# A change to a kernel

A Trainium2 kernel in raw Bass. Each change is traced through the code before it is run; then its result is given, and at the end why.

## The inputs

From the reference program:

~~~python
kernel_name = 'mk_xattn_ffn_d1_seqx_r4_6feb5a'
~~~

The reference program's inputs, by name, type and shape:

~~~text
x: float32 [4, 1024, 256]
ctx_1024: float32 [4, 154, 256]
mask_SxS2_bk0: bool [1024, 154]
L0_xattn_Wq: float32 [256, 256]
L0_xattn_bq: float32 [256]
L0_xattn_Wk: float32 [256, 256]
L0_xattn_bk: float32 [256]
L0_xattn_Wv: float32 [256, 256]
L0_xattn_bv: float32 [256]
L0_ffn_gate_w: float32 [16, 256]
L0_ffn_w_gate: float32 [16, 256, 128]
L0_ffn_w_up: float32 [16, 256, 128]
L0_ffn_w_down: float32 [16, 128, 256]
L0_ffn_sw_gate: float32 [256, 128]
L0_ffn_sw_up: float32 [256, 128]
L0_ffn_sw_down: float32 [128, 256]
~~~

## The kernel

This version passes the check below. Parts that the changes do not touch are left out, as marked.

~~~python
from contextlib import ExitStack
import concourse.bass as bass
from concourse import mybir
ALU = mybir.AluOpType
ACT = mybir.ActivationFunctionType
AX_X = mybir.AxisListType.X
F32 = mybir.dt.float32
F32R = mybir.dt.float32r
U32 = mybir.dt.uint32
U8 = mybir.dt.uint8
P = 128
LN_EPS = 1e-5
NORM_EPS = 1e-12
MASKED = -3e38
HI, LO = 0, 1
# ... lines 16 to 25 left out
def xattn_moe_kernel(nc, x, ctx, mask, Wq, bq, Wk, bk, Wv, bv, gate_w, w_gate, w_up, w_down,
                     sw_gate, sw_up, sw_down, out):
    B, S, D = x.shape
    KEYS = ctx.shape[1]
    E, _, H = w_gate.shape
# ... lines 31 to 33 left out
    CHUNKS = B * S // TOK
    KD = D // P
    NE = E + 1
    TAIL = KEYS - P
    PAD = 32
    STACK = 3 * PAD
    KROW = P + PAD
    PAIRS = E // 2
# ... lines 42 to 45 left out
    REST = (B - 1) * KEYS
# ... lines 47 to 49 left out
    assert S == 2 * TOK and KD == 2 and H == P and 0 < TAIL < PAD and E % 4 == 0 and NE % 2 == 1 and B == 4
    assert REST <= 512 and 2 * E * TILES == P and B * PAD == P
    x_rows = x.rearrange("b s d -> (b s) d").rearrange("(c j p) d -> c p j d", p=P, j=TILES)
    c_rows = nc.dram_tensor("c_rows", [E, TOK], F32, kind="Internal").ap()
# ... lines 54 to 56 left out
    with ExitStack() as stack:
# ... lines 58 to 62 left out
        ident = sb("ident", [P, P])
# ... lines 64 to 67 left out
        Vtail = sb("Vtail", [STACK, B, D], F32R)
        vt = sb("vt", [B * PAD, 2, D], F32R)
        G = sb("G", [P, KD, 2 * E], F32R)
        hs = sb("hs", [P, 2, 2, TOK], F32R)
        A = sb("A", [P, B, KD, KEYS])
        brow = sb("brow", [P, B * KEYS])
        V = sb("V", [P, B, 2, D], F32R)
        bv_row = sb("bv_row", [1, D])
        bv_places = sb("bv_places", [1, B * PAD])
        keep = sb("keep", [P, S // P, KEYS])
# ... lines 78 to 83 left out
        keepb = sb("keepb", [P, TILES, KEYS])
        att = sb("att", [P, TILES, KROW])
        esum = att[:, :, KEYS]
# ... lines 87 to 89 left out
        route = sb("route", [P, 4, TILES, E])
# ... lines 91 to 96 left out
        zT = sb("zT", [TILES * 2 * E, D])
# ... lines 98 to 102 left out
        gsq = sb("gsq", [E, 4])
# ... lines 104 to 110 left out
        C0, C1 = D, 2 * D + B * D
        C2 = C1 + KD * B * KEYS
        gw_in = cb_flat[0:E, 0:D]
        ctx_main = cb_flat[:, C0:C0 + B * D].rearrange("p (b d) -> p b d", b=B)
        ctx_tail = cb_flat[:, C0 + B * D:C1]
        KT = cb_flat[:, C1:C2].rearrange("p (k c) -> p k c", k=KD)
        ctxT = cb_flat[:, C2:C2 + KD * B * KROW].rearrange("p (k b c) -> p k b c", k=KD, b=B)
        assert C2 + KD * B * KROW <= PLACES * 2 * TOK and C1 >= 2 * TOK - D
        wk_in = x2[:, 1, 0:KD, :]
        wv_in = x2[:, 1, KD:2 * KD, :]
# ... lines 121 to 124 left out
        ctxTt = hidden[:, 1, 1, 0:KD * B * PAD].rearrange("p (k c) -> p k c", k=KD)
        gw_n = zT[0:E, 0:D]
        mask_in = cT[:].bitcast(U8)[:, 0:S // P * KEYS].rearrange("p (t k) -> p t k", k=KEYS)
        def banks(name):
            return stack.enter_context(nc.psum_tensor(name, [P, 2, 512], F32))
        gate_ps, up_ps, y_ps, f_ps = (banks(n) for n in ("gate_ps", "up_ps", "y_ps", "f_ps"))
        (ctx0_loaded, ctx1_loaded, wk_loaded, wq_loaded, wv_loaded, bk_loaded, bq_loaded, gw_loaded, mask_loaded,
         bv_loaded, x_half, x_loaded, stored, c_stored, x_blocked, p_stored, p_moved, t_stored, t_moved) = (
            sem(n) for n in ("ctx0_loaded", "ctx1_loaded", "wk_loaded", "wq_loaded", "wv_loaded", "bk_loaded",
# ... lines 134 to 137 left out
        (consts_set, tail_zeroed, ctx_turned, ctxT_read, wq_turned, wq_summed, wq_mean, wqT_read, kt_made, kt_read, a_made, a_read,
         bq_spread, brow_made, brow_scaled, v_made, v_hi, v_lo, vt_made, vt0_split, vt_split, vt_loaded, gate_summed, gate_inv, gate_scaled,
         gate_turned, gate_split, keep_set, pads_set, bias_first, w_hi, w_lo_dve, w_lo_pool) = (
            sem(n) for n in ("consts_set", "tail_zeroed", "ctx_turned", "ctxT_read", "wq_turned", "wq_summed", "wq_mean", "wqT_read", "kt_made",
                             "kt_read", "a_made", "a_read", "bq_spread", "brow_made", "brow_scaled", "v_made",
                             "v_hi", "v_lo", "vt_made", "vt0_split", "vt_split", "vt_loaded", "gate_summed", "gate_inv", "gate_scaled", "gate_turned",
                             "gate_split", "keep_set", "pads_set", "bias_first", "w_hi", "w_lo_dve", "w_lo_pool"))
# ... lines 145 to 174 left out
        def y_of(c, j):
            if c == CHUNKS - 1 and j == TILES - 1:
                return f_ps[:, 0, 0:D]
            return y_ps[:, j // 2, (j % 2) * D:(j % 2 + 1) * D]
# ... lines 179 to 182 left out
        def _(sp):
# ... lines 184 to 224 left out
            def spread(c, pair):
                if pair >= PLACES:
                    sp.wait_ge(h_done, upto(c, NE, 2 * (pair - PLACES) + 3 + FREE))
                else:
# ... lines 229 to 238 left out
                    if c == 0 and pair == 2:
                        sp.wait_ge(v_made, B)
# ... lines 241 to 248 left out
                    sp.wait_ge(y_added, upto(CHUNKS - 1, 2, i + 1 + FREE))
                    sp.dma_start(out_rows[CHUNKS - 1, :, j0:j1, :], x2[:, 1, j0:j1, :]).then_inc(stored, 16)
            def move_v_tails():
                sp.wait_ge(vt_split, 2)
                for row, part in ((0, HI), (PAD, HI), (2 * PAD, LO)):
                    for b in range(1, B):
                        sp.dma_start(Vtail[row:row + PAD, b, :].bitcast(F32),
                                     vt[b * PAD:(b + 1) * PAD, part, :].bitcast(F32)) \
                            .then_inc(vt_loaded, 16)
            sp.sem_inc(stored, 16 * FREE)
            sp.dma_start(ctx_main[:, 0, :], ctx[0, 0:P, :]).then_inc(ctx0_loaded, 16)
            sp.wait_ge(tail_zeroed, 1)
            for b in range(B):
                sp.dma_start(ctx_tail[PAD * b:PAD * b + TAIL, :], ctx[b, P:KEYS, :]).then_inc(ctx0_loaded, 16)
            sp.dma_start(xin[:, 0:2, :], x_rows[0][:, 0:2, :]).then_inc(x_half, 16)
            sp.dma_start(xin[:, 2:4, :], x_rows[0][:, 2:4, :]).then_inc(x_loaded, 16)
            sp.dma_start(bk_col[:], bk.rearrange("(k p) -> p k", p=P), allow_slow_non_contiguous=True) \
                .then_inc(bk_loaded, 16)
# ... lines 267 to 275 stand in the diff
            load_stage(STAGES)
            load_x_blocks(1)
            load_stage(STAGES + 1)
            move_v_tails()
            load_x(1)
            load_stage(STAGES + 2)
            spread(0, 0)
            spread(0, 1)
            load_stage(STAGES + 3)
            spread(0, 2)
            spread(0, 3)
            load_stage(EARLY + 2)
            load_stage(EARLY + 3)
            spread(0, PLACES)
            load_stage(EARLY + 4)
            store_probs(1)
            load_stage(EARLY + 5)
            load_probs(1)
# ... lines 294 to 322 left out
        def _(pe):
            mm = nc.tensor.matmul
            turn = nc.tensor.transpose
            def three_pass(ps, pairs, first, last):
                for i, ((lh, ll), (rh, rl)) in enumerate(pairs):
                    mm(ps, lh, rh, start=first and i == 0, stop=False)
                    mm(ps, lh, rl, start=False, stop=False)
                    ins = mm(ps, ll, rh, start=False, stop=last and i == len(pairs) - 1)
                return ins
            def keep_warm():
                pe.wait_ge(consts_set, 1)
                for _ in range(WARM):
                    turn(up_ps[:, 0, 0:P], ident[:], ident[:])
            def turn_ctx_first():
                pe.wait_ge(ctx0_loaded, 16 * (1 + B))
                for k in range(KD):
                    turn(y_ps[:, 0, k * P:(k + 1) * P], ctx_main[:, 0, k * P:(k + 1) * P], ident[:])
                for k in range(KD):
                    ins = turn(y_ps[:, 0, (KD + k) * P:(KD + k + 1) * P], ctx_tail[:, k * P:(k + 1) * P], ident[:])
                ins.then_inc(ctx_turned, 1)
            def turn_wq():
                pe.wait_ge(wq_loaded, 16)
                for m in range(KD):
                    for k in range(KD):
                        ins = turn(gate_ps[:, 0, m * D + k * P:m * D + (k + 1) * P], wq_in[:, k, m * P:(m + 1) * P],
                                   ident[:])
                ins.then_inc(wq_turned, 1)
# ... lines 350 to 359 stand in the diff
                pe.wait_ge(ctxT_read, 2)
                for m in range(KD):
                    for k in range(KD):
# ... lines 363 to 377 stand in the diff
                for k in range(KD):
                    for m in range(KD):
                        ins = mm(gate_ps[:, 1, k * KEYS:(k + 1) * KEYS], wqT[:, m, k * P:(k + 1) * P],
                                 KT[:, m, 0:KEYS], start=m == 0, stop=m == KD - 1)
                ins.then_inc(a_made, 1)
            def keys_by_wq_rest(k):
                if k == 0:
                    pe.wait_ge(a_read, 1)
                else:
                    pe.wait_ge(brow_scaled, 2)
                for m in range(KD):
                    ins = mm((gate_ps, y_ps)[k][:, 1, 0:REST], wqT[:, m, k * P:(k + 1) * P], KT[:, m, KEYS:B * KEYS],
                             start=m == 0, stop=m == KD - 1)
                ins.then_inc(a_made, 1)
            def bias_row_first():
                pe.wait_ge(bq_spread, 1)
                pe.wait_ge(kt_read, 2)
                for m in range(KD):
                    ins = mm(up_ps[:, 1, 0:KEYS], bq_rep[:, m, :], KT[:, m, 0:KEYS], start=m == 0, stop=m == KD - 1)
                ins.then_inc(brow_made, 1)
            def bias_row_rest():
                pe.wait_ge(kt_read, 4)
                for m in range(KD):
                    ins = mm(y_ps[:, 1, 0:REST], bq_rep[:, m, :], KT[:, m, KEYS:B * KEYS], start=m == 0,
                             stop=m == KD - 1)
                ins.then_inc(brow_made, 1)
            def value_tails():
                pe.wait_ge(wv_loaded, 16)
                pe.wait_ge(ctxT_read, 3)
                for k in range(KD):
                    mm(y_ps[:, 0, D:2 * D], ctxTt[:, k, :], wv_in[:, k, :], start=k == 0, stop=False)
# ... lines 409 to 418 stand in the diff
                    pe.wait_ge(c_read, 1)
                for k in range(KD):
                    ins = mm(to, ctxT[:, k, b, 0:P], wv_in[:, k, :], start=k == 0, stop=k == KD - 1)
                ins.then_inc(v_made, 1)
# ... lines 423 to 429 stand in the diff
                    for j in js(q):
                        ins = turn(f_ps[:, q, k * HALF + (j % 2) * P:k * HALF + (j % 2 + 1) * P],
                                   src[:, j, k * P:(k + 1) * P], ident[:])
                ins.then_inc(turned, 1)
            def turn_x_first(q):
                pe.wait_ge((x_half, x_loaded)[q], 16)
                turn_half(xin, t1_turned, q)
            def turn_ln2_first(q):
                pe.wait_ge(ln2_done, q + 1)
                turn_half(xn, t2_turned, q)
            def scores(c, q):
                if c == 0:
                    pe.wait_ge(t1_read, q + 1)
                else:
                    pe.wait_ge(x_swapped, c)
                    if q == 0:
                        pe.wait_ge(z_summed, upto(c - 1, 1, 1))
                    else:
                        pe.wait_ge(c_read, upto(c - 1, 1, 1))
                if c == 1:
                    pe.wait_ge(v_lo, B - 1 + q)
                if c == 0 and q == 0:
                    pe.wait_ge(a_read, 1)
                if c == 2 and q == 0:
                    pe.wait_ge(a_read, 3)
                for j in js(q):
                    to = f_ps[:, q, (j % 2) * KEYS:(j % 2 + 1) * KEYS]
                    for k in range(KD):
                        ins = mm(to, xs[:, k, j * P:(j + 1) * P], A[:, c // 2, k, :], start=k == 0, stop=k == KD - 1)
                ins.then_inc(scored, 1)
            def turn_p_first(q):
                pe.wait_ge(exped, 2 * (q + 1))
                pe.wait_ge(pads_set, 1)
                for j in js(q):
                    turn(f_ps[:, q, (j % 2) * P:(j % 2 + 1) * P], att[:, j, 0:P], ident[:])
                for j in js(q):
                    ins = turn(f_ps[0:PAD, q, HALF + (j % 2) * P:HALF + (j % 2 + 1) * P], att[:, j, P:KROW], ident[:])
                ins.then_inc(p_turned, 1)
            def attend(c, q):
                pe.wait_ge(p_hi, of_probs(c, 6, 3, 3 * (q + 1) if c == 0 else 3))
                pe.wait_ge(p_lo, of_probs(c, 4, 2, 2 * (q + 1) if c == 0 else 2))
# ... lines 471 to 476 stand in the diff
                for j in js(q):
                    to = f_ps[:, q, (j % 2) * D:(j % 2 + 1) * D]
                    t = slice(j * P, (j + 1) * P)
                    three_pass(to, [((xT[:, par, HI, 0, t], xT[:, par, LO, 0, t]), (V[:, b, HI, :], V[:, b, LO, :]))],
                               first=True, last=False)
                    ins = mm(to, ptail[:, t], Vtail[:, b, :], start=False, stop=True)
                ins.then_inc(attended, 1)
            def logits(c):
                pe.wait_ge(t2_hi, upto(c, 2, 2))
                pe.wait_ge(t2_lo, upto(c, 2, 2))
                if c == 0:
                    pe.wait_ge(gate_split, 2)
                par = c % 2
                for k in range(KD):
                    mm(f_ps[0:2 * E, 0, :], G[:, k, :], xT[:, par, HI, k, :], start=k == 0, stop=False)
                for k in range(KD):
                    ins = mm(f_ps[0:E, 0, :], G[:, k, 0:E], xT[:, par, LO, k, :], start=False, stop=k == KD - 1)
                ins.then_inc(routed_z, 1)
            def turn_z(c):
                pe.wait_ge(z_read, upto(c, 1, 1))
                turn(f_ps[:, 0, 0:TILES * 2 * E], zT[:, 0:P], ident[:]).then_inc(z_turned, 1)
            def turn_c(c):
                pe.wait_ge(combined, upto(c, 1, 1))
                turn(f_ps[0:TILES * E, 1, 0:P], cw.rearrange("p j e -> p (j e)"), ident[:]).then_inc(c_turned, 1)
            def first_of(c, e, ps, col, free, done):
                i, par = slot(c, e), c % 2
                if e == 0:
                    pe.wait_ge(t2_hi, upto(c, 2, 2))
                    pe.wait_ge(t2_lo, upto(c, 2, 2))
                if c == 0:
                    pe.wait_ge(w_hi, e + 1)
# ... lines 508 to 513 stand in the diff
                ins = three_pass(ps[:, i, :], [((W[:, e, HI, col + k * H:col + (k + 1) * H],
                                                 W[:, e, LO, col + k * H:col + (k + 1) * H]),
                                                (xT[:, par, HI, k, :], xT[:, par, LO, k, :])) for k in range(KD)],
                                 first=True, last=True)
                ins.then_inc(done, 1)
            def gate(c, e):
                c, e = nxt(c, e)
                first_of(c, e, gate_ps, 0, silu_done, gate_done)
            def up(c, e):
                c, e = nxt(c, e)
                first_of(c, e, up_ps, UP0, prod_done, up_done)
            def down(c, e):
                i = slot(c, e)
                pe.wait_ge(h_hi, upto(c, NE, e + 1 + FREE))
                pe.wait_ge(h_lo, upto(c, NE, e + 1 + FREE))
                if e == 0:
                    pe.wait_ge(y_added, upto(c, 2, FREE))
                    if c == 0:
                        pe.wait_ge(v_lo, 2)
                        pe.wait_ge(a_read, 3)
                for j in range(TILES):
                    t = slice(j * P, (j + 1) * P)
                    alone = c == CHUNKS - 1 and j >= 2
                    ins = three_pass(y_of(c, j),
                                     [((hs[:, i, HI, t], hs[:, i, LO, t]),
                                       (W[:, e, HI, DN0:DN0 + D], W[:, e, LO, DN0:DN0 + D]))],
                                     first=e == 0 and (j % 2 == 0 or alone),
                                     last=e == NE - 1 and (j % 2 == 1 or alone))
                    if e == NE - 1 and (j == 1 or c == CHUNKS - 1 and j == 2):
                        ins.then_inc(y_half, 1)
                ins.then_inc(down_done, 1)
            def front(at, c):
                for part in due(PE_AT, "scores", at):
                    scores(c, part)
                for part in due(PE_AT, "attend", at):
                    attend(c, part)
                if due(PE_AT, "logits", at):
                    logits(c)
                if due(PE_AT, "turn_z", at):
                    turn_z(c)
                if due(PE_AT, "turn_c", at):
                    turn_c(c)
            pe.sem_inc(down_done, FREE)
            keep_warm()
            turn_wq()
            turn_ctx_first()
# ... lines 560 to 583 stand in the diff
            gate(0, 0)
            turn_z(0)
            keys_by_wq_rest(1)
            up(0, 0)
            gate(0, 1)
            up(0, 1)
            turn_c(0)
            values(2, f_ps[:, 0, 0:D])
            gate(0, 2)
            up(0, 2)
            values(3, f_ps[:, 1, 0:D])
            for c in range(CHUNKS):
                ahead = c + 1 < CHUNKS
                for s in range(NE):
                    if not ahead and s + AHEAD == NE - 1:
                        gate(c, NE - 1)
                        up(c, NE - 1)
                    down(c, s)
                    if ahead:
# ... lines 603 to 605 left out
                        up(c, s + AHEAD)
                    if c == 0 and s == 0:
                        gate(c, s + AHEAD + 1)
                        up(c, s + AHEAD + 1)
                    if ahead:
                        front(s + .5, c + 1)
        @block.scalar
        def _(act):
            af = nc.scalar.activation
            def load_weights():
                act.dma_start(wq_in, Wq.rearrange("(k p) e -> p k e", p=P)).then_inc(wq_loaded, 16)
                act.dma_start(wk_in, Wk.rearrange("(k p) e -> p k e", p=P)).then_inc(wk_loaded, 16)
            def read_ctx_first():
                act.wait_ge(ctx_turned, 1)
                af(ctxT[:, :, 0, 0:P], y_ps[:, 0, 0:D].rearrange("p (k c) -> p k c", k=KD), ACT.Copy) \
                    .then_inc(ctxT_read, 1)
                af(ctxT[:, :, :, P:KROW], y_ps[:, 0, D:2 * D].rearrange("p (k b c) -> p k b c", k=KD, b=B), ACT.Copy) \
                    .then_inc(ctxT_read, 1)
            def read_ctx_tails():
# ... lines 625 to 631 stand in the diff
                act.wait_ge(consts_set, 2)
                af(keep[:, t0:t1, :], mask_in[:, t0:t1, :], ACT.Identity, scale=-MASKED, bias=masked[:, 0:1]) \
                    .then_inc(keep_set, 1)
            def read_keys_first():
                act.wait_ge(bk_loaded, 16)
                act.wait_ge(kt_made, 1)
                for m in range(KD):
                    af(KT[:, m, 0:KEYS], y_ps[:, 1, m * KEYS:(m + 1) * KEYS], ACT.Identity, bias=bk_col[:, m:m + 1]) \
                        .then_inc(kt_read, 1)
            def read_keys_rest(m):
                act.wait_ge(kt_made, 2 + m)
                af(KT[:, m, KEYS:B * KEYS], (y_ps, up_ps)[m][:, 1, 0:REST], ACT.Identity, bias=bk_col[:, m:m + 1]) \
                    .then_inc(kt_read, 1)
            def read_a_first():
                act.wait_ge(a_made, 1)
                af(A[:, 0, :, :], gate_ps[:, 1, 0:KD * KEYS].rearrange("p (k q) -> p k q", k=KD), ACT.Copy,
                   scale=SCALE).then_inc(a_read, 1)
            def read_a_rest(k):
                act.wait_ge(a_made, 2 + k)
                af(A[:, 1:B, k, :], (gate_ps, y_ps)[k][:, 1, 0:REST].rearrange("p (b q) -> p b q", q=KEYS), ACT.Copy,
                   scale=SCALE).then_inc(a_read, 1)
            def bias_row_first():
                act.wait_ge(brow_made, 1)
                af(brow[:, 0:KEYS], up_ps[:, 1, 0:KEYS], ACT.Copy, scale=SCALE).then_inc(brow_scaled, 1)
            def bias_row_rest():
                act.wait_ge(brow_made, 2)
# ... lines 658 to 673 stand in the diff
                af(W[:, e, HI, :], stage[:, e % STAGES, :], ACT.Copy).then_inc(w_hi, 1)
            def read_t1_first(q):
                act.wait_ge(t1_turned, q + 1)
                af(xs[:, :, q * HALF:(q + 1) * HALF], f_ps[:, q, :].rearrange("p (k t) -> p k t", k=KD), ACT.Copy) \
                    .then_inc(t1_read, 1)
            def t2_hi_first(q):
                act.wait_ge(t2_turned, q + 1)
                af(xT[:, 0, HI, :, q * HALF:(q + 1) * HALF], f_ps[:, q, :].rearrange("p (k t) -> p k t", k=KD),
                   ACT.Copy).then_inc(t2_hi, 1)
            def write_t2_hi(c):
                act.wait_ge(t_moved, upto(c - 1, 16, 16))
                for k in range(KD):
                    af(xT[:, c % 2, HI, k, :], tT[:, k, :], ACT.Copy).then_inc(t2_hi, 1)
            def exps(c, q):
                act.wait_ge(maxed, upto(c, 2, q + 1))
                for j in js(q):
                    af(att[:, j, 0:KEYS], att[:, j, 0:KEYS], ACT.Exp, bias=nmax[:, j:j + 1],
                       accum_out=att[:, j, KEYS:KEYS + 1]).then_inc(exped, 1)
            def probs_hi_first(q):
                act.wait_ge(p_turned, q + 1)
                t = slice(q * HALF, (q + 1) * HALF)
                af(xT[:, 0, HI, 0, t], f_ps[:, q, 0:HALF], ACT.Copy).then_inc(p_hi, 1)
                af(ptail[0:PAD, t], f_ps[0:PAD, q, HALF:2 * HALF], ACT.Copy).then_inc(p_hi, 1)
                act.wait_ge(p_hi, 3 * q + 2)
                af(ptail[2 * PAD:STACK, t], ptail[0:PAD, t].bitcast(F32), ACT.Copy).then_inc(p_hi, 1)
            def write_probs_hi(c):
                act.wait_ge(p_moved, upto(c - 1, 32, 32))
                af(xT[:, c % 2, HI, 0, :], pT, ACT.Copy).then_inc(p_hi, 1)
                for row in (0, 2 * PAD):
                    af(ptail[row:row + PAD, :], pT_tail, ACT.Copy).then_inc(p_hi, 1)
            def read_z(c):
                act.wait_ge(routed_z, upto(c, 1, 1))
                for j in range(TILES):
                    ins = af(zT[j * 2 * E:(j + 1) * 2 * E, 0:P], f_ps[0:2 * E, 0, j * P:(j + 1) * P], ACT.Copy)
                ins.then_inc(z_read, 1)
            def tanh_scores(c):
                act.wait_ge(z_summed, upto(c, 1, 1))
                act.wait_ge(inv_norms, upto(c, 1, 1))
                for j in range(TILES):
                    ins = af(z[:, j, :], z[:, j, :], ACT.Tanh, scale=inorm[:, j:j + 1])
                ins.then_inc(tanh_z, 1)
            def combine_rows(c):
# ... lines 716 to 720 left out
                af(cT[0:TILES * E, 0:P], f_ps[0:TILES * E, 1, 0:P], ACT.Copy).then_inc(c_read, 1)
# ... lines 722 to 725 left out
                act.dma_start(c_rows.rearrange("e (j t) -> j e t", j=TILES), cT[0:TILES * E, 0:P]) \
                    .then_inc(c_stored, 16)
            def tanh_gate(c, e):
# ... lines 729 to 734 left out
                af(ew[:, i, :], gate_ps[:, i, :], ACT.Tanh, scale=0.5).then_inc(tanh_done, 1)
            def hidden_hi(c, e):
# ... lines 737 to 740 left out
                af(hs[:, i, HI, :], h[:, i, :], ACT.Copy).then_inc(h_hi, 1)
# ... lines 742 to 749 left out
                    read_z(c)
                if due(ACT_AT, "tanh_scores", at):
                    tanh_scores(c)
                if due(ACT_AT, "combine_rows", at):
                    combine_rows(c)
            act.sem_inc(h_hi, FREE)
            load_weights()
            read_ctx_first()
            read_t1_first(0)
            read_keys_first()
            write_keep(0, 2)
            read_t1_first(1)
            read_a_first()
            bias_row_first()
            write_keep(2, 4)
            read_ctx_tails()
            router_norms()
            split_hi(0)
            exps(0, 0)
# ... lines 769 to 789 stand in the diff
            tanh_gate(0, 0)
            read_a_rest(1)
            tanh_gate(0, 1)
            combine_rows(0)
            hidden_hi(0, 0)
            write_v_hi(2, f_ps[:, 0, 0:D])
            for c in range(CHUNKS):
                ahead = c + 1 < CHUNKS
                for s in range(NE):
                    if s + 2 < NE or ahead:
                        tanh_gate(c, s + 2)
                    if c == 0 and s == 0:
                        write_v_hi(3, f_ps[:, 1, 0:D])
                    if ahead:
                        front(s, c + 1)
                    if s + 1 < NE or ahead:
                        hidden_hi(c, s + 1)
                    if c == 0 and s + EARLY < NE:
                        split_hi(s + EARLY)
                    if ahead:
                        front(s + .5, c + 1)
        @block.vector
        def _(dve):
            V_ = nc.vector
            def spread_bq():
                dve.wait_ge(bq_loaded, 16)
                dve.wait_ge(consts_set, 1)
                for m in range(KD):
                    ins = V_.tensor_scalar(bq_rep[:, m, :], ident[:], 0.0, bq_col[:, m:m + 1], ALU.mult, ALU.add)
                ins.then_inc(bq_spread, 1)
            def write_v_lo(b, ps):
                dve.wait_ge(v_hi, b + 1)
                V_.tensor_tensor(V[:, b, LO, :], ps, V[:, b, HI, :].bitcast(F32), ALU.subtract).then_inc(v_lo, 1)
            def mean_wq():
                dve.wait_ge(wq_turned, 1)
                V_.tensor_reduce(wq_sum[:, 0:KD], gate_ps[:, 0, :].rearrange("p (m d) -> p m d", m=KD), AX_X, ALU.add) \
                    .then_inc(wq_summed, 1)
                dve.wait_ge(wq_summed, 1)
                V_.tensor_scalar(wq_sum[:, KD:2 * KD], wq_sum[:, 0:KD], -1.0 / D, None, ALU.mult).then_inc(wq_mean, 1)
            def write_wqT():
                dve.wait_ge(wq_mean, 1)
                for m in range(KD):
                    ins = V_.tensor_scalar(wqT[:, m, :], gate_ps[:, 0, m * D:(m + 1) * D], wq_sum[:, KD + m:KD + m + 1],
                                           None, ALU.add)
# ... lines 834 to 840 stand in the diff
                    ins = V_.tensor_scalar(Vtail[row:row + PAD, 0, :], y_ps[0:PAD, 0, D:2 * D], 1.0, None, ALU.mult)
                ins.then_inc(vt0_split, 1)
            def vt_lo_first():
                dve.wait_ge(vt0_split, 1)
                V_.tensor_tensor(Vtail[2 * PAD:STACK, 0, :], y_ps[0:PAD, 0, D:2 * D], Vtail[0:PAD, 0, :].bitcast(F32),
                                 ALU.subtract).then_inc(vt0_split, 1)
            def write_vt_lo():
                dve.wait_ge(vt_split, 1)
                V_.tensor_tensor(vt[:, LO, :], y_ps[:, 0, D:2 * D], vt[:, HI, :].bitcast(F32), ALU.subtract) \
                    .then_inc(vt_split, 1)
            def router_scaled():
                dve.wait_ge(gate_inv, 1)
# ... lines 853 to 859 stand in the diff
                dve.wait_ge(brow_scaled, 1)
                V_.tensor_tensor(keepb[:, 2 * q:2 * q + 2, :], keep[:, 2 * q:2 * q + 2, :],
                                 brow[:, 0:KEYS].unsqueeze(1).broadcast_to([P, 2, KEYS]), ALU.add) \
                    .then_inc(bias_first, 1)
            def split_lo(e):
                dve.wait_ge(w_hi, e + 1)
                V_.tensor_tensor(W[:, e, LO, :], stage[:, e % STAGES, :], W[:, e, HI, :].bitcast(F32),
                                 ALU.subtract).then_inc(w_lo_dve, 1)
            def ln_stats(src, first, done, c, q):
                for j in js(q):
                    ins = V_.bn_stats(stats[:, j, :], src[:, j, :])
                ins.then_inc(bn_step, 1)
                dve.wait_ge(bn_step, upto(c, 4, q + 1 if first else q + 3))
                for j in js(q):
                    ins = V_.bn_aggr(meanvar[:, j, :], stats[:, j, :])
                ins.then_inc(done, 1)
            def ln_scale(src, rstd_ready, done, c, q):
                dve.wait_ge(rstd_ready, upto(c, 2, q + 1))
                for j in js(q):
                    ins = V_.tensor_scalar(xn[:, j, :], src[:, j, :], meanvar[:, j, 0:1], rstd[:, j:j + 1],
                                           ALU.subtract, ALU.mult)
# ... lines 881 to 900 left out
            def t2_lo_first(q):
                dve.wait_ge(t2_hi, q + 1)
                t = slice(q * HALF, (q + 1) * HALF)
                V_.tensor_tensor(xT[:, 0, LO, :, t], f_ps[:, q, :].rearrange("p (k t) -> p k t", k=KD),
                                 xT[:, 0, HI, :, t].bitcast(F32), ALU.subtract).then_inc(t2_lo, 1)
            def write_t2_lo(c):
                for k in range(KD):
                    dve.wait_ge(t2_hi, upto(c, 2, k + 1))
                    V_.tensor_tensor(xT[:, c % 2, LO, k, :], tT[:, k, :], xT[:, c % 2, HI, k, :].bitcast(F32),
                                     ALU.subtract).then_inc(t2_lo, 1)
            def mask_and_max(c, q):
# ... lines 912 to 919 left out
                for j in js(q):
                    ins = V_.scalar_tensor_tensor(out=att[:, j, 0:KEYS], in0=f_ps[:, q, (j % 2) * KEYS:(j % 2 + 1) * KEYS],
                                                  scalar=rstd[:, j:j + 1], in1=keepb[:, j, :], op0=ALU.mult, op1=ALU.add)
                ins.then_inc(scaled, 1)
                dve.wait_ge(scaled, upto(c, 2, q + 1))
                V_.tensor_reduce(nmax[:, 2 * q:2 * q + 2], att[:, 2 * q:2 * q + 2, 0:KEYS], AX_X, ALU.max, negate=True) \
# ... lines 926 to 929 left out
            def write_probs_lo(c):
                dve.wait_ge(p_hi, of_probs(c, 6, 3, 3))
                V_.tensor_tensor(xT[:, c % 2, LO, 0, :], pT, xT[:, c % 2, HI, 0, :].bitcast(F32), ALU.subtract) \
# ... lines 933 to 935 left out
            def probs_lo_first(q):
                dve.wait_ge(p_hi, 3 * q + 2)
                t = slice(q * HALF, (q + 1) * HALF)
                V_.tensor_tensor(xT[:, 0, LO, 0, t], f_ps[:, q, 0:HALF], xT[:, 0, HI, 0, t].bitcast(F32),
# ... lines 940 to 942 left out
            def residual(c, q):
# ... lines 944 to 947 left out
                for j in js(q):
                    ins = V_.scalar_tensor_tensor(out=x2[:, c % 2, j, :], in0=f_ps[:, q, (j % 2) * D:(j % 2 + 1) * D],
                                                  scalar=rsum[:, j:j + 1], in1=xin[:, j, :],
                                                  op0=ALU.mult, op1=ALU.add)
# ... lines 952 to 957 left out
            def sum_logits(c):
                dve.wait_ge(z_turned, upto(c, 1, 1))
                V_.tensor_reduce(z, f_ps[:, 0, 0:TILES * 2 * E].rearrange("p (j t e) -> p j e t", j=TILES, t=2),
                                 AX_X, ALU.add).then_inc(z_summed, 1)
            def top_eight(c):
                dve.wait_ge(tanh_z, upto(c, 1, 1))
                V_.tensor_scalar(score, z, 0.5, 0.5, ALU.mult, ALU.add).then_inc(scores_set, 1)
# ... lines 965 to 972 left out
            def weights(c):
# ... lines 974 to 977 left out
                for j in range(TILES):
                    ins = V_.tensor_scalar(cw[:, j, :], cw[:, j, :], srec[:, j:j + 1], 0.5, ALU.mult, ALU.mult)
                ins.then_inc(combined, 1)
            def silu_up(c, e):
# ... lines 982 to 984 left out
                V_.scalar_tensor_tensor(out=ew[:, i, :], in0=ew[:, i, :], scalar=1.0, in1=gate_ps[:, i, :],
                                        op0=ALU.add, op1=ALU.mult).then_inc(silu_done, 1)
                dve.wait_ge(silu_done, upto(c, NE, e + 1 + FREE))
                dve.wait_ge(up_done, upto(c, NE, e + 1))
                V_.tensor_tensor(ew[:, i, :], ew[:, i, :], up_ps[:, i, :], ALU.mult).then_inc(prod_done, 1)
            def hidden_lo(c, e):
# ... lines 991 to 993 left out
                V_.tensor_tensor(hs[:, i, LO, :], h[:, i, :], hs[:, i, HI, :].bitcast(F32), ALU.subtract) \
                    .then_inc(h_lo, 1)
            def add_y_last():
                c = CHUNKS - 1
                for i, (j0, j1) in enumerate(((0, 2), (2, 3), (3, 4))):
# ... lines 999 to 1003 left out
                    V_.tensor_tensor(v, v, y_ps[:, 0, :] if i == 0 else y_of(c, j0), ALU.add).then_inc(y_added, 1)
            def add_y(c):
                for q in range(2):
# ... lines 1007 to 1011 left out
                    V_.tensor_tensor(v, v, y_ps[:, q, :], ALU.add).then_inc(y_added, 1)
# ... lines 1013 to 1033 left out
                if due(DVE_AT, "top_eight", at):
                    top_eight(c)
                if due(DVE_AT, "weights", at):
                    weights(c)
            def soon(at, c):
                for part in due(DVE_SOON, "ln1", at):
                    ln1(c, part)
                if due(DVE_SOON, "swap_x", at):
                    swap_x(c)
            for s_ in (silu_done, prod_done, h_lo):
                dve.sem_inc(s_, FREE)
            dve.sem_inc(y_added, FREE)
            mean_wq()
            write_wqT()
            ln1(0, 0)
            spread_bq()
            ln1(0, 1)
            add_bias_first(0)
            add_bias_first(1)
# ... lines 1053 to 1074 stand in the diff
            split_lo(3)
            sum_logits(0)
            top_eight(0)
            weights(0)
            silu_up(0, 0)
            silu_up(0, 1)
            hidden_lo(0, 0)
            write_v_lo(2, f_ps[:, 0, 0:D])
            swap_x(1)
            split_lo(4)
            ln1(1, 0)
            ln1(1, 1)
            for c in range(CHUNKS):
                ahead = c + 1 < CHUNKS
                for s in range(NE):
                    if s + 2 < NE or ahead:
                        silu_up(c, s + 2)
                    if c == 0 and s == 0:
                        write_v_lo(3, f_ps[:, 1, 0:D])
# ... lines 1094 to 1110 left out
        def _(pool):
            pg = nc.gpsimd
            def setup():
                pg.memset(ctx_tail, 0.0).then_inc(tail_zeroed, 1)
                pg.memset(ident[:], 0.0)
# ... lines 1116 to 1118 left out
                pg.affine_select(out=ident[:], in_=ident[:], compare_op=ALU.not_equal, fill=1.0, base=0,
                                 pattern=[[-1, P]], channel_multiplier=1).then_inc(consts_set, 1)
                pg.memset(masked[:], MASKED).then_inc(consts_set, 1)
                pg.memset(att[:, :, KEYS + 1:KROW], 0.0).then_inc(pads_set, 1)
                pg.memset(bv_places[:].rearrange("o (b r) -> o b r", r=PAD)[:, :, TAIL:TAIL + 1], 1.0).then_inc(pads_set, 1)
            def gate_norm():
                pool.wait_ge(gate_summed, 1)
                pg.tensor_scalar(gsq[:, 1:2], gsq[:, 0:1], 1.0, NORM_EPS ** 2, ALU.mult, ALU.max) \
                    .then_inc(pool_step, 1)
                pool.wait_ge(pool_step, 2)
                pg.tensor_tensor(gsq[:, 2:3], gsq[:, 1:2], minus_half[0:E, 0:1], ALU.pow).then_inc(gate_inv, 1)
            def split_lo(e):
                pool.wait_ge(w_hi, e + 1)
                pg.tensor_tensor(W[:, e, LO, :], stage[:, e % STAGES, :], W[:, e, HI, :].bitcast(F32),
                                 ALU.subtract).then_inc(w_lo_pool, 1)
            def inverse_std(stats_ready, done, first, c, q):
                pool.wait_ge(stats_ready, upto(c, 2, q + 1))
                j = slice(2 * q, 2 * q + 2)
                pg.tensor_scalar(var_eps[:, j], meanvar[:, j, 1], LN_EPS, 1.0, ALU.add, ALU.mult).then_inc(std_step, 1)
                pool.wait_ge(std_step, upto(c, 4, q + 1 if first else q + 3))
                pg.tensor_tensor(rstd[:, j], var_eps[:, j], minus_half[:, j], ALU.pow).then_inc(done, 1)
            def add_bias(c):
# ... lines 1141 to 1145 left out
                pg.tensor_tensor(keepb[:], keep[:, (c % 2) * TILES:(c % 2 + 1) * TILES, :],
                                 brow[:, c // 2 * KEYS:(c // 2 + 1) * KEYS].unsqueeze(1)
                                 .broadcast_to([P, TILES, KEYS]), ALU.add).then_inc(bias_added, 1)
# ... lines 1149 to 1152 left out
            def inverse_norm(c):
                pool.wait_ge(ln2_rstd, upto(c, 2, 2))
                pg.tensor_tensor(rsq, rstd, rstd, ALU.mult).then_inc(norm_step, 1)
                pool.wait_ge(norm_step, upto(c, 3, 1))
                pg.tensor_tensor(nsq, rsq, meanvar[:, :, 1], ALU.mult).then_inc(norm_step, 1)
                pool.wait_ge(norm_step, upto(c, 3, 2))
                pg.tensor_scalar(nsq, nsq, 4.0 * D, 4.0 * NORM_EPS ** 2, ALU.mult, ALU.max).then_inc(norm_step, 1)
# ... lines 1160 to 1163 left out
            def weighted(c, e):
# ... lines 1165 to 1169 left out
                if e == 0:
                    if c == 0:
                        pool.wait_ge(brow_made, 2)
                    pg.tensor_scalar(h[:, i, :], ew[:, i, :], 0.5, 1.0, ALU.mult, ALU.mult).then_inc(h_done, 1)
                else:
# ... lines 1175 to 1178 left out
                    pg.tensor_tensor(h[:, i, :], ew[:, i, :], cb[:, pair % PLACES, (e - 1) % 2, :], ALU.mult) \
# ... lines 1180 to 1235 left out
~~~

## The check

Each version is built for the chip and then run in the instruction-level simulator with its race detector on. The run must end, and the outputs must be finite and agree with the reference within bounds. A version can fail by a data race, a semaphore race, a deadlock, NaN or inf, wrong values, a read of memory that it has not written, or a refusal by the build. The simulator fills memory that was never written with NaN and refuses most reads of bytes that still belong to an earlier tile.

## Change 1, to the kernel above

~~~diff
--- before.py
+++ after.py
@@ -267,9 +267,9 @@
             sp.dma_start(bq_col[:], bq.rearrange("(k p) -> p k", p=P), allow_slow_non_contiguous=True) \
                 .then_inc(bq_loaded, 16)
             sp.dma_start(mask_in[:], mask.rearrange("(t p) k -> p t k", p=P)).then_inc(mask_loaded, 16)
+            sp.dma_start(wv_in, Wv.rearrange("(k p) e -> p k e", p=P)).then_inc(wv_loaded, 16)
             sp.dma_start(ctx_main[:, 1:B, :], ctx[1:B, 0:P, :].rearrange("b p d -> p b d")).then_inc(ctx1_loaded, 16)
             sp.dma_start(bv_row[:], bv.partition_broadcast(1)).then_inc(bv_loaded, 16)
-            sp.dma_start(wv_in, Wv.rearrange("(k p) e -> p k e", p=P)).then_inc(wv_loaded, 16)
             sp.dma_start(gw_in, gate_w).then_inc(gw_loaded, 16)
             for e in range(STAGES):
                 load_stage(e)
@@ -350,10 +350,11 @@
             def turn_ctx_rest(k):
                 if k == 0:
                     pe.wait_ge(ctx1_loaded, 16)
+                    pe.wait_ge(wqT_read, 1)
                 else:
-                    pe.wait_ge(wqT_read, 1)
+                    pe.wait_ge(kt_read, 2)
                 for b in range(1, B):
-                    ins = turn((up_ps, gate_ps)[k][:, 0, (b - 1) * P:b * P], ctx_main[:, b, k * P:(k + 1) * P], ident[:])
+                    ins = turn((gate_ps[:, 0], y_ps[:, 1])[k][:, (b - 1) * P:b * P], ctx_main[:, b, k * P:(k + 1) * P], ident[:])
                 ins.then_inc(ctx_turned, 1)
             def keys_first():
                 pe.wait_ge(wk_loaded, 16)
@@ -363,15 +364,15 @@
                         ins = mm(y_ps[:, 1, m * KEYS:(m + 1) * KEYS], wk_in[:, k, m * P:(m + 1) * P],
                                  ctxT[:, k, 0, 0:KEYS], start=k == 0, stop=k == KD - 1)
                 ins.then_inc(kt_made, 1)
-            def keys_rest(m):
+            def keys_rest(m, k):
                 if m == 0:
                     pe.wait_ge(ctxT_read, 5)
                 else:
                     pe.wait_ge(brow_scaled, 1)
-                for k in range(KD):
-                    ins = mm((y_ps, up_ps)[m][:, 1, 0:REST].rearrange("p (b c) -> p b c", c=KEYS),
-                             wk_in[:, k, m * P:(m + 1) * P], ctxT[:, k, 1:B, 0:KEYS], start=k == 0, stop=k == KD - 1)
-                ins.then_inc(kt_made, 1)
+                ins = mm((y_ps, up_ps)[m][:, 1, 0:REST].rearrange("p (b c) -> p b c", c=KEYS),
+                         wk_in[:, k, m * P:(m + 1) * P], ctxT[:, k, 1:B, 0:KEYS], start=k == 0, stop=k == KD - 1)
+                if k == KD - 1:
+                    ins.then_inc(kt_made, 1)
             def keys_by_wq_first():
                 pe.wait_ge(wqT_read, 1)
                 pe.wait_ge(kt_read, 2)
@@ -409,10 +410,15 @@
                 pe.wait_ge(bv_loaded, 16)
                 pe.wait_ge(pads_set, 2)
                 mm(y_ps[:, 0, D:2 * D], bv_places[:], bv_row[:], start=False, stop=True).then_inc(vt_made, 1)
+            def values_first(k):
+                if k == 0:
+                    pe.wait_ge(wv_loaded, 16)
+                ins = mm(up_ps[:, 0, 0:D], ctxT[:, k, 0, 0:P], wv_in[:, k, :], start=k == 0, stop=k == KD - 1)
+                if k == KD - 1:
+                    ins.then_inc(v_made, 1)
             def values(b, to):
                 if b == 1:
                     pe.wait_ge(v_lo, 1)
-                    pe.wait_ge(vt_split, 2)
                 elif b == 2:
                     pe.wait_ge(z_summed, 1)
                 elif b == 3:
@@ -423,7 +429,7 @@
             def turn_router():
                 pe.wait_ge(gate_scaled, 1)
                 for k in range(KD):
-                    ins = turn(up_ps[:, 0, k * E:(k + 1) * E], gw_n[:, k * P:(k + 1) * P], ident[0:E, 0:E])
+                    ins = turn(up_ps[:, 0, D + k * E:D + (k + 1) * E], gw_n[:, k * P:(k + 1) * P], ident[0:E, 0:E])
                 ins.then_inc(gate_turned, 1)
             def turn_half(src, turned, q):
                 for k in range(KD):
@@ -471,6 +477,8 @@
                 if c % 2 == 0:
                     pe.wait_ge(v_hi, c // 2 + 1)
                     pe.wait_ge(v_lo, c // 2 + 1)
+                if c == 0:
+                    pe.wait_ge(vt0_split, 2)
                 if c == 2:
                     pe.wait_ge(vt_loaded, 16 * 3 * (B - 1))
                 par, b = c % 2, c // 2
@@ -508,6 +516,7 @@
                     pe.wait_ge(*low_split(e))
                     if e == 0:
                         pe.wait_ge(gate_split, 2)
+                        pe.wait_ge(v_lo, 2)
                     if e == 1:
                         pe.wait_ge(a_read, 2)
                 pe.wait_ge(free, upto(c, NE, e - 1 + FREE))
@@ -560,24 +569,27 @@
             turn_x_first(0)
             keys_first()
             turn_x_first(1)
+            values_first(0)
             keys_by_wq_first()
             bias_row_first()
             scores(0, 0)
             scores(0, 1)
             turn_ctx_rest(0)
             turn_ctx_rest(1)
+            values_first(1)
             value_tails()
-            values(0, y_ps[:, 0, 0:D])
             turn_p_first(0)
             turn_p_first(1)
-            keys_rest(0)
+            keys_rest(0, 0)
             attend(0, 0)
             attend(0, 1)
-            keys_rest(1)
-            values(1, y_ps[:, 0, 0:D])
+            keys_rest(0, 1)
+            keys_rest(1, 0)
+            keys_rest(1, 1)
+            values(1, up_ps[:, 0, 0:D])
             turn_router()
+            turn_ln2_first(0)
             bias_row_rest()
-            turn_ln2_first(0)
             turn_ln2_first(1)
             keys_by_wq_rest(0)
             logits(0)
@@ -625,7 +637,7 @@
                 af(ctxTt, y_ps[:, 0, D:2 * D].rearrange("p (k c) -> p k c", k=KD), ACT.Copy).then_inc(ctxT_read, 1)
             def read_ctx_rest(k):
                 act.wait_ge(ctx_turned, 2 + k)
-                af(ctxT[:, k, 1:B, 0:P], (up_ps, gate_ps)[k][:, 0, 0:(B - 1) * P].rearrange("p (b c) -> p b c", c=P),
+                af(ctxT[:, k, 1:B, 0:P], (gate_ps[:, 0], y_ps[:, 1])[k][:, 0:(B - 1) * P].rearrange("p (b c) -> p b c", c=P),
                    ACT.Copy).then_inc(ctxT_read, 1)
             def write_keep(t0, t1):
                 act.wait_ge(mask_loaded, 16)
@@ -658,16 +670,18 @@
                 af(brow[:, KEYS:B * KEYS], y_ps[:, 1, 0:REST], ACT.Copy, scale=SCALE).then_inc(brow_scaled, 1)
             def write_v_hi(b, ps):
                 act.wait_ge(v_made, b + 1)
+                if b == 1:
+                    act.wait_ge(gate_turned, 1)
                 af(V[:, b, HI, :], ps, ACT.Copy).then_inc(v_hi, 1)
             def write_vt_hi():
-                act.wait_ge(v_lo, 1)
+                act.wait_ge(vt0_split, 2)
                 af(vt[:, HI, :], y_ps[:, 0, D:2 * D], ACT.Copy).then_inc(vt_split, 1)
             def router_norms():
                 act.wait_ge(gw_loaded, 16)
                 af(gw_n, gw_in, ACT.Square, accum_out=gsq[:, 0:1]).then_inc(gate_summed, 1)
             def router_hi():
                 act.wait_ge(gate_turned, 1)
-                af(G[:, :, 0:E], up_ps[:, 0, 0:KD * E].rearrange("p (k e) -> p k e", k=KD), ACT.Copy) \
+                af(G[:, :, 0:E], up_ps[:, 0, D:D + KD * E].rearrange("p (k e) -> p k e", k=KD), ACT.Copy) \
                     .then_inc(gate_split, 1)
             def split_hi(e):
                 act.wait_ge(staged[e % STAGES], 48 * (e // STAGES + 1))
@@ -769,21 +783,21 @@
             read_ctx_rest(0)
             read_ctx_rest(1)
             exps(0, 1)
-            split_hi(1)
             probs_hi_first(0)
             probs_hi_first(1)
+            split_hi(1)
             write_vt_hi()
+            split_hi(2)
             read_keys_rest(0)
-            split_hi(2)
+            write_keep(4, 8)
             read_keys_rest(1)
-            write_keep(4, 8)
-            write_v_hi(1, y_ps[:, 0, 0:D])
+            write_v_hi(1, up_ps[:, 0, 0:D])
+            router_hi()
+            t2_hi_first(0)
             split_hi(3)
             bias_row_rest()
-            router_hi()
+            t2_hi_first(1)
             split_hi(4)
-            t2_hi_first(0)
-            t2_hi_first(1)
             read_a_rest(0)
             read_z(0)
             tanh_scores(0)
@@ -834,7 +848,7 @@
                 ins.then_inc(wqT_read, 1)
             def write_v_hi_first():
                 dve.wait_ge(v_made, 1)
-                V_.tensor_scalar(V[:, 0, HI, :], y_ps[:, 0, 0:D], 1.0, None, ALU.mult).then_inc(v_hi, 1)
+                V_.tensor_scalar(V[:, 0, HI, :], up_ps[:, 0, 0:D], 1.0, None, ALU.mult).then_inc(v_hi, 1)
             def vt_hi_first():
                 dve.wait_ge(vt_made, 1)
                 for row in (0, PAD):
@@ -853,7 +867,7 @@
                 V_.tensor_scalar(gw_n, gw_in, gsq[:, 2:3], None, ALU.mult).then_inc(gate_scaled, 1)
             def router_lo():
                 dve.wait_ge(gate_split, 1)
-                V_.tensor_tensor(G[:, :, E:2 * E], up_ps[:, 0, 0:KD * E].rearrange("p (k e) -> p k e", k=KD),
+                V_.tensor_tensor(G[:, :, E:2 * E], up_ps[:, 0, D:D + KD * E].rearrange("p (k e) -> p k e", k=KD),
                                  G[:, :, 0:E].bitcast(F32), ALU.subtract).then_inc(gate_split, 1)
             def add_bias_first(q):
                 dve.wait_ge(keep_set, q + 1)
@@ -1053,22 +1067,22 @@
             mask_and_max(0, 0)
             mask_and_max(0, 1)
             write_v_hi_first()
+            write_v_lo(0, up_ps[:, 0, 0:D])
+            router_scaled()
             vt_hi_first()
             vt_lo_first()
-            write_v_lo(0, y_ps[:, 0, 0:D])
             sum_reciprocal(0)
             probs_lo_first(0)
             probs_lo_first(1)
-            write_vt_lo()
-            router_scaled()
             residual(0, 0)
             ln2(0, 0)
             residual(0, 1)
             ln2(0, 1)
             ln2_scale(0, 0)
+            write_vt_lo()
             ln2_scale(0, 1)
+            write_v_lo(1, up_ps[:, 0, 0:D])
             router_lo()
-            write_v_lo(1, y_ps[:, 0, 0:D])
             t2_lo_first(0)
             t2_lo_first(1)
             split_lo(2)
~~~

### Trace

1. Hunks in order.
- SP: the `wv_in` load moves ahead of the `ctx_main[:, 1:B]` and `bv_row` loads (`wv_loaded`).
- `turn_ctx_rest`: k=0 now writes gate_ps bank 0 and k=1 y_ps bank 1; waits `wqT_read`, `kt_read` 2.
- `keys_rest(m, k)`: one matmul per call, with the increment on the last k.
- `values_first(k)` is new, on up_ps bank 0 columns 0:D. `values(1)` loses `vt_split` 2.
- `turn_router` moves to up_ps bank 0 columns D on.
- `attend` gains `vt0_split` 2; `first_of` e=0 gains `v_lo` 2.
- PE order: split key and value groups; `turn_ln2_first(0)` before `bias_row_rest`.
- ACT: `read_ctx_rest` sources; `write_v_hi(1)` gains `gate_turned`; `write_vt_hi` waits `vt0_split` 2; `router_hi` source; new order.
- DVE: V tile 0 and 1 read from up_ps bank 0; `router_lo` source; new order.

2. The SP move. `wv_in` is `x2[:, 1, KD:2 * KD, :]`, and no wait sits between the moved lines. `values_first(0)` waits `wv_loaded` 16 before its read. The move closes.

3. Operands of `values_first(0)`. It reads `ctxT[:, 0, 0, 0:P]`. `keys_first`, earlier on PE, holds `pe.wait_ge(ctxT_read, 2)`, and the first increment follows the ACT write of that slice for both k. That closes it.

4. Does the group left open in up_ps bank 0 survive? Between k=0 and k=1, PE writes gate_ps bank 1 (`keys_by_wq_first`), up_ps bank 1 (`bias_row_first`), f_ps (`scores`), gate_ps bank 0 and y_ps bank 1 (`turn_ctx_rest`). The Trainium skill's PSUM page states that a first matmul clears written-bits over one bank and its quadrants; none of these is up_ps bank 0. The partial sum is kept.

5. `keys_rest(0, 0)` opens y_ps bank 1. `attend` writes only f_ps, then `keys_rest(0, 1)` closes it and increments `kt_made` to 2; `keys_rest(1, 1)` makes 3. ACT waits 2 and 3. Counts agree.

6. Reuse of the banks by `turn_ctx_rest`. In gate_ps bank 0, `wqT_read` 1 follows the last DVE read. In y_ps bank 1, `kt_read` 2 follows both reads by `read_keys_first`. Then `keys_rest(0, 0)` waits `ctxT_read` 5 = 2 + 1 + 2, so the context transposes have been read. `ctx_turned` still climbs 2, 3 as `read_ctx_rest` expects.

7. y_ps bank 0. `value_tails` writes D:2D after `ctxT_read` 3. DVE `vt_hi_first` and `vt_lo_first` read it, and `write_vt_hi` on ACT waits `vt0_split` 2, after both. `write_vt_lo` waits `vt_split` 1. Dropping `vt_split` 2 from `values(1)` is harmless because that call now writes up_ps. `down(0, 0)` waits `v_lo` 2, which follows `write_vt_lo` in DVE order and whose increment fires after it. Vtail tile 0 is guarded by `vt0_split` 2 in `attend`.

8. Could a wait cycle form? PE `turn_p_first` needs `exped`, not the DVE values. ACT `write_vt_hi` needs DVE past `router_scaled`, which needs `gate_inv` from the Pool, which needs `gate_summed`, made by ACT before `split_hi(0)`. Pool's order is left out; a Pool `split_lo(1)` ahead of `gate_norm` would need `w_hi` 2, whose ACT instruction follows `probs_hi_first(1)`, needing PE and ACT work already reachable and, on the DVE, nothing from `router_scaled` on. `t2_hi_first(0)` needs `turn_ln2_first(0)`, now ahead of PE `bias_row_rest`; ACT `bias_row_rest` then precedes `t2_hi_first(1)`, matching PE. The stage wait constants are left out, but `split_hi(4)` only moves behind PE and DVE work that does not need it in the printed lines. No cycle appears.

9. up_ps bank 0, PE against readers. `values(1)` waits `v_lo` 1, after both DVE reads of tile 0. `turn_router` then writes columns D on. `write_v_hi(1)` holds `act.wait_ge(gate_turned, 1)`, so ACT does not read while PE writes. `up(0, 0)` waits `v_lo` 2 and `gate_split` 2, after the last readers of both engines. PE is ordered.

10. up_ps bank 0, ACT against DVE. After the change ACT runs `write_v_hi(1, up_ps[:, 0, 0:D])`, raising `v_hi` to 2, then at once `router_hi`, which reads `up_ps[:, 0, D:D + KD * E]`. Its only wait is `gate_turned` 1, already met. DVE runs `write_v_lo(1, up_ps[:, 0, 0:D])`, whose wait is `v_hi` 2. Is anything between the two reads? `write_v_lo(1)` precedes `router_lo`, so the `gate_split` 1 wait comes after it, and `router_hi` does not wait `v_lo` 2. From `v_hi` = 2 on, ACT reads D on and DVE reads 0:D, both on 128 partitions of one bank, with no order in either direction.

11. Does a pair of reads count? The PSUM page of the Trainium skill says that two engines on one bank and quadrant at once collide, ACT read with DVE read included, at disjoint columns too, and that the colliding reads return wrong data. Before the change, V tile 1 lay in y_ps bank 0 and the router in up_ps bank 0, so this pair could not meet. Elsewhere the code orders such pairs: `probs_lo_first` waits `3 * q + 2`, past both ACT reads of the f_ps bank, and `write_vt_hi` waits past both DVE reads where `vt_made` alone would give the data.

12. The remaining changes. `router_lo` waits `gate_split` 1, after the ACT read, and follows `write_v_lo(1)`. `turn_ln2_first(0)` writes f_ps bank 0 after `ln2_done` 1, which follows `residual(0, 0)`. G's columns and the D offset agree between writer and both readers; D + KD*E must stay within 512, and with D = 256 and 2·E·TILES = 128 with TILES = 4, E = 16, it ends at 288.

13. Weighing. Bits, counts and data paths hold. The one opening is the unordered ACT and DVE pair in up_ps bank 0. Whether they overlap depends on when DVE reaches `write_v_lo(1)`, but no semaphore orders them. The forecast is a bank conflict, with doubt about whether a pair of reads is reported.

Verdict before the run: it fails with a data race (chance of passing: 42 in 100).

### Result

The version failed with a data race.

~~~text
PsumBankConflict: PSUM bank conflict (core 0): DVE READ(up_ps) and the earlier Activation READ(up_ps) both use PSUM bank 2, partitions 0-31, and nothing orders them: the earlier instruction is Activation instruction #35 and engine DVE is only synchronized with Activation instructions through #34.
Prior Instruction I-4971 : ACT Activation wait:S[gate_turned]>=1 out=[dt.float32r@G_set:[[64, 128], [32, 2], [1, 16]]] in=[dt.float32@up_ps_set+256:[[1024, 128], [1, 32]], 0, 1, 0] func=ActivationFunctionType.Copy  update:S[gate_split]++1
Current Instruction I-6175 : DVE TensorTensor wait:S[v_hi]>=2 out=[dt.float32r@V_set+768:[[2048, 128], [1, 256]]] in=[dt.float32@up_ps_set:[[1024, 128], [1, 256]], dt.float32@V_set+512:[[2048, 128], [1, 256]]] op=AluOpType.subtract  update:S[v_lo]++1
~~~

## Trying a fix

Step 10 found this fault: Activation #35 is `router_hi`, reading `up_ps+256`, and the DVE read at `up_ps+0` waits `v_hi` 2, which covers ACT only through #34. A repair must finish both ACT reads before `v_hi` reaches 2; calling `router_hi` first supplies that without a new wait.

~~~diff
--- before.py
+++ after.py
@@ -792,6 +792,6 @@
             write_keep(4, 8)
             read_keys_rest(1)
+            router_hi()
             write_v_hi(1, up_ps[:, 0, 0:D])
-            router_hi()
             t2_hi_first(0)
             split_hi(3)
~~~

With `router_hi` first, `v_hi` 2 comes from the later ACT instruction, so `write_v_lo(1)` and `router_lo` both follow the two ACT reads. Both ACT calls already wait `gate_turned` 1 and PE raises `v_made` before it, so no wait cycle is added. Counts stay the same. The remaining risk is a second fault behind the first, perhaps in the reordered Pool or stage waits, whose lines are left out. Chance of passing: 85 in 100.

The patched version passed the check.

The run confirms that calling `router_hi` first cures the conflict; the patched version was not run on a chip. It puts `write_v_hi(1)`, and through `v_hi` 2 also the DVE's `write_v_lo(1)`, after `router_hi`. "A repair must finish both ACT reads before `v_hi` reaches 2" is too strict: `router_hi` could instead stay second and wait `v_lo` 2, by the printed lines; that version was not run. "the reordered Pool" is false: change 1 edits no Pool line.

## Why change 1 failed

The rule that decides the case is the one in step 11, as the message applies it: two engines on one bank and quadrant conflict when nothing orders them, reads against reads and disjoint columns included. Before the change, tile 1 lay in y_ps bank 0, apart from the router's up_ps bank.

On a chip, if the two reads overlap, the skill page says that the error is raised and that colliding reads mostly get wrong data; whether they overlap in time was not run.

The trace in hindsight. The forecast was right, by the true cause. Steps 10 and 11 decided it, and both hold. The result settles the doubt in step 13 "about whether a pair of reads is reported": it is reported.

Step 8 rested on left-out lines, namely the Pool's order and the stage waits; the patched version's pass shows no deadlock there in the simulator. Step 12's E = 16 follows from `2 * E * TILES == P` with TILES = 4, and its D = 256 from KD = 2 and P = 128, so its end at 288 stands.

To carry over. When a change moves a tile into a PSUM bank that holds another tile, list every read and write of both tiles by engine and check that each cross-engine pair on the same 32-partition quadrant of that bank is ordered by semaphores, directly or through other instructions, reads of disjoint columns included.
